# A change to a kernel

A Trainium2 kernel in raw Bass. Each change is traced through the code before it is run; then its result is given, and at the end why.

## The inputs

From the reference program:

~~~python
kernel_name = 'mk_flamingo_gated_d2_seqx_r8_b89a95'
~~~

The reference program's inputs, by name, type and shape:

~~~text
x: float32 [4, 512, 128]
ctx_1024: float32 [4, 77, 128]
g_xattn: float32 [2]
g_ffn: float32 [2]
L0_ffn_router_w: float32 [128, 64]
L0_ffn_shared_gate_w: float32 [128, 64]
L0_ffn_shared_up_w: float32 [128, 64]
L0_ffn_shared_down_w: float32 [64, 128]
L0_ffn_expert_gate_k: float32 [64, 128, 64]
L0_ffn_expert_up_k: float32 [64, 128, 64]
L0_ffn_expert_down_k: float32 [64, 64, 128]
L1_xattn_Wq: float32 [128, 128]
L1_xattn_bq: float32 [128]
L1_xattn_Wk: float32 [128, 128]
L1_xattn_bk: float32 [128]
L1_xattn_Wv: float32 [128, 128]
L1_xattn_bv: float32 [128]
L1_xattn_Wo: float32 [128, 128]
L1_xattn_bo: float32 [128]
L1_ffn_gate_w: float32 [8, 128]
L1_ffn_wg: float32 [8, 344, 128]
L1_ffn_wu: float32 [8, 344, 128]
L1_ffn_wd: float32 [8, 128, 344]
L1_ffn_swg: float32 [344, 128]
L1_ffn_swu: float32 [344, 128]
L1_ffn_swd: float32 [128, 344]
~~~

## The kernel

This version passes the check below. Parts that the changes do not touch are left out, as marked.

~~~python
from contextlib import ExitStack
import concourse.bass as bass
import concourse.mybir as mybir
from concourse.alu_op_type import AluOpType as ALU
F32 = mybir.dt.float32
F32R = mybir.dt.float32r
F16 = mybir.dt.float16
U32 = mybir.dt.uint32
I32 = mybir.dt.int32
ACT = mybir.ActivationFunctionType
AX_X = mybir.AxisListType.X
P = 128
# ... lines 13 to 16 left out
def program(nc, x, ctx_1024, g_xattn, g_ffn, r0_w, sg0, su0, sd0, eg0, eu0, ed0,
# ... lines 18 to 24 left out
    CH, CW = 15, 35
    COLS = CH * CW
    PAD = COLS - S
    HALF = (KEYS + 1) // 2
# ... lines 29 to 31 left out
    SLOTS = HALF + CH - 1
    MEET = HALF - 1
    FIRST_SLOT = [0, 64]
    LSLOT = 64 + SLOTS + 1
    LANE = LSLOT * CW
    ON_LANE = SLOTS * CW
    assert 2 * HALF - KEYS in (0, 1) and HALF <= DIST_ROWS and 16 * B == 64
    def lanes(d, b):
        return slice(64 * d + 16 * b, 64 * d + 16 * b + CH)
    def columns(c):
        return min(CW, S - CW * c)
# ... lines 43 to 53 left out
    ROUTE1_TILES = [slice(0, TILES - TPB), slice(TILES - TPB, TILES), slice(0, TILES)]
# ... lines 55 to 79 left out
    with ctx:
        def sb(name, shape, dt=F32):
            return ctx.enter_context(nc.sbuf_tensor(name, shape, dt))
        def sem(name):
            return ctx.enter_context(nc.semaphore(name))
# ... lines 85 to 89 left out
        scr_d = nc.dram_tensor("scr_d", (B, CH, LSLOT, CW), F32).ap()
# ... lines 91 to 95 left out
        scr_on = nc.dram_tensor("scr_on", (2, B, CH + 1, SLOTS, CW), F32).ap()
# ... lines 97 to 124 left out
        lane_columns = sb("lane_columns", [P, CW + 1])
# ... lines 126 to 189 left out
        dl = view([SLOTS, CW])
        rst = view([SLOTS + 1, CW + 1])
        MST = 16
        assert SLOTS - MST <= MEET
        mst = view([MST, CW])
        lg = view([SLOTS + 1, 2, CW], F16)
        mark[0] = 0
        pmask = view([B, COLS + PAD])
        qex = view([SLOTS + 1, CW + 1])
        pair = view([SLOTS + 1, CW], F16)
        thr = view([SLOTS + 1, CW], F16)
        ent = view([SLOTS + 1, CW], F16)
        on = view([SLOTS, CW])
        PIECE, AHEAD = 4, 16
        PIECES = [(SLOTS - PIECE * (g + 1), SLOTS - PIECE * g) for g in range(SLOTS // PIECE - 1)]
        PIECES.append((0, PIECES[-1][0]))
        ON_PARTS = [(25, SLOTS), (13, 25), (0, 13)]
        ON_PIECES = [1 + [p[0] for p in PIECES].index(first) for first, last in ON_PARTS]
# ... lines 208 to 260 left out
        s_xT = sem("xT_ready")
        s_logit = sem("router_logits")
        s_score = sem("router_scores")
        s_rsub = sem("router_shifted")
        s_rexp = sem("router_exp")
        s_rcp = sem("router_sums_inverted")
        s_dif = sem("router_chosen_scores")
        s_sel = sem("router_chosen_weights")
        s_wt = sem("router_weights_ready")
        s_mst = [sem(f"mask0_stored{b}") for b in range(B)] + [sem("mask1_stored")]
        s_pin = [sem(f"prep_loaded{j}") for j in range(2)]
        s_pzero = sem("prep_zeroed")
        s_pt = sem("prep_transposed")
        s_pout = sem("prep_copied")
        s_pst = [sem(f"prep_stored{j}") for j in range(2)]
        FF = [dict((n, sem(f"ff{f}_{n}")) for n in (
            "whi", "wlo", "gate", "up", "silu", "t", "act", "ahi", "alo", "down", "yT", "back")) for f in range(2)]
        FF_RAW = [[sem(f"ff{f}_raw_loaded{j}") for j in range(2)] for f in range(2)]
        FF_MASK = [[sem(f"ff{f}_mask_loaded{j}") for j in range(2)] for f in range(2)]
        s_mask1 = [sem(f"ff0_group1_mask_loaded{b}") for b in range(B)]
        RAW_DMAS, MASK_DMAS = [4, 1], 2
        def raw_loaded(f, g):
            return 16 * RAW_DMAS[f] * (g // 2 + 1)
        def mask_loaded(half):
            return 16 * MASK_DMAS * half
        def products(f, u):
            return u - CHUNKS * SHARED[f]
        s_x = [sem(f"x_loaded{b}") for b in range(B)]
        s_ctx = sem("ctx_loaded")
        s_crev = sem("ctx_reversed")
        s_cz = sem("ctx_padding_zeroed")
        s_lt = sem("lane_table_product")
        s_lc = sem("lane_table_copied")
        s_lane = sem("lane_columns_ready")
        s_meet = sem("meeting_sums")
        s_mcol = sem("meeting_column")
        s_mrep = sem("meeting_column_by_lane")
        s_gate = sem("gates_loaded")
        s_zero = sem("scratch_zeroed")
        s_pool = sem("pool_step")
        s_dve = sem("dve_step")
        s_act = sem("act_step")
        s_bn = sem("ln_var_ready")
        s_std = sem("ln_std_ready")
        s_rstd = sem("ln_rstd_ready")
        s_xn = sem("xn_ready_dve")
        s_xnp = sem("xn_ready_pool")
        s_xt = sem("xn_transposed")
        s_xhi = sem("xn_hi_ready")
        s_sq = sem("xn_squared")
        s_xlo = sem("xn_lo_ready_dve")
        s_xlp = sem("xn_lo_ready_pool")
        s_ct = sem("ctx_transposed")
        s_ctn = sem("ctxT_scaled")
        s_ab = sem("dist_products")
        s_aa = sem("ctx_squared_sums")
        s_d2 = sem("dist_squared")
        s_root = sem("dist_root")
        s_dist = sem("dist_ready")
        s_blank = sem("lanes_blank")
        s_dst = [sem(f"dist_stored{b}") for b in range(B)]
        s_dst2 = [sem(f"dist_later_stored{d}") for d in range(2)]
        s_dld = sem("dist_lanes")
        s_dld2 = sem("dist_later_lanes")
        s_upper = sem("wave_upper")
        s_scan = sem("wave_row")
        s_steps = sem("wave_steps")
        s_pair = sem("back_pairs")
        s_exit = sem("back_exits")
        s_ent = sem("back_entries")
        s_on = sem("path_cells")
        s_onst = [sem(f"path_stored{d}") for d in range(2)]
        s_path = [sem(f"path_rows{d}") for d in range(2)]
        s_xa = sem("aligned_sum")
        s_upd = sem("x_updated")
        s_out = sem("out_stored")
        x_t = x.rearrange("b (q p) h -> b p q h", p=P)
        out_t = out.rearrange("b (q p) h -> b p q h", p=P)
        def at(t, offset, ap):
            return bass.AP(tensor=t.tensor, offset=t.offset + offset, ap=ap)
        def sl(b):
            return slice(S * b, S * (b + 1))
        def wait_low(engine, k, b):
            pool_before = POOL_LOW * min(max(k - 1, 0), 2)
            if k in (1, 2) and b < POOL_LOW:
                engine.wait_ge(s_xlp, pool_before + b + 1)
            else:
                engine.wait_ge(s_xlo, B * (k - 1) + b + 1 - pool_before - (POOL_LOW if k in (1, 2) else 0))
        def query_bank(n):
            return ps[4 + n % 2]
        def turn_bank(k, b):
            return ps[(b, b % 2, b % 2, max(b - 1, 0))[k]]
        def score_bank(j):
            return bank_quad[:, 2 * (j % 3) - 2:2 * (j % 3)] if j < 7 and j % 3 else bank_pair
        def dist_bank(b):
            return ps[B + b]
        def logit_bank(f, b):
            E = EXPERTS[f]
            bank, col = (2 + b % 2, 0) if f == 0 else (3, b * TPB * E)
            return ps[bank][:, col:col + TPB * E].rearrange("p (t e) -> p t e", e=E)
        def prep_rows(first, last):
            found = []
            for m, (shared, experts) in enumerate(((swg1, wg1), (swu1, wu1))):
                if first < I1:
                    n = min(last, I1) - first
                    found.append((slice(0, n), m, shared[first:first + n, :]))
                if last > I1:
                    n = max(first, I1)
                    found.append((slice(n - first, last - first), m, experts.rearrange("e i h -> (e i) h")[n - I1:last - I1, :]))
            return found
        def store_dist(engine, d, b, first, last, stored):
            rows = slice(64 * d + first, 64 * d + last)
            engine.dma_start(at(scr_d[b], rows.start * CW, [[CW, last - first], [LANE + CW, CH], [1, CW]]),
                             d2[rows, b, :].rearrange("i (c w) -> i c w", w=CW)).then_inc(stored, 16)
        def load_lanes(engine, d, b, first, last, loaded):
            engine.dma_start(dl[lanes(d, b), first:last].rearrange("c s w -> c (s w)"),
                             scr_d[b, :, FIRST_SLOT[d] + first:FIRST_SLOT[d] + last].rearrange("c s w -> c (s w)")).then_inc(loaded, 16)
        def later_rows(engine, d):
            engine.wait_ge(s_zero, 16 * -(-LSLOT // SLOTS))
            engine.wait_ge(s_dist, B)
            for b in range(B):
                store_dist(engine, d, b, FIRST_ROWS, DIST_ROWS, s_dst2[d])
        def later_lanes(engine, d):
            for b in range(B):
                engine.wait_ge(s_dst[b], 32)
            engine.wait_ge(s_dst2[d], 16 * B)
            for b in range(B):
                load_lanes(engine, d, b, FIRST_ROWS, SLOTS, s_dld2)
        def lanes_laid(engine):
            engine.wait_ge(s_dld, 16 * 2 * B)
        def store_path(engine, part, d):
            first, last = ON_PARTS[part]
            engine.wait_ge(s_on, 2 * ON_PIECES[part])
            engine.dma_start(scr_on[d, :, :, first:last, :].rearrange("b c s w -> (b c) (s w)"),
                             on[64 * d:64 * (d + 1), first:last].rearrange("c s w -> c (s w)")).then_inc(s_onst[d], 16)
        def load_path(engine, part, d):
            first, last = ON_PARTS[part][0], (HALF, LOWER)[d] if part == 0 else ON_PARTS[part][1]
            engine.wait_ge(s_onst[d], 16 * (part + 1))
            for b in range(B):
                cells = pmask[64 * d + first:64 * d + last, b, PAD * (1 - d):PAD * (1 - d) + COLS].rearrange("i (c w) -> i c w", w=CW)
# ... lines 401 to 406 stand in the diff
                engine.wait_ge(s_pt, g - 1)
            if r1 - r0 < P:
                engine.wait_ge(s_pzero, 1)
            for rows, m, src in prep_rows(r0, r1):
                engine.dma_start(prep_in[rows, j, P * m:P * (m + 1)], src).then_inc(s_pin[j], 16)
            at_row = 0
            for e, i, n in pieces(r0, r1):
                wd = swd1 if e < 0 else wd1[e]
                engine.dma_start(prep_in[:, j, DOWN + at_row:DOWN + at_row + n], wd[:, i:i + n]).then_inc(s_pin[j], 16)
                at_row += n
        def prep_span(g):
            return P * g, min(P * (g + 1), I1 * (E1 + 1))
        block = ctx.enter_context(nc.Block())
        POOL_CONST = 25
        @block.sync
        def _(sp):
            for b in range(B):
                sp.dma_start(x_res[:, TPB * b:TPB * (b + 1), :], x_t[b]).then_inc(s_x[b], 16)
                if b == 0:
                    sp.wait_ge(s_cz, 2)
                    sp.dma_start(ctx_sb[0:HALF], ctx_1024[:, 0:HALF].rearrange("b k d -> k b d")).then_inc(s_ctx, 16)
            sp.dma_start(gates[:, 0:2], g_xattn.partition_broadcast(P)).then_inc(s_gate, 16)
            sp.dma_start(gates[:, 2:4], g_ffn.partition_broadcast(P)).then_inc(s_gate, 16)
            sp.dma_start(router[0][:], r0_w).then_inc(s_rw[0], 16)
            for m, w in enumerate((Wq, Wk, Wv, Wo)):
                sp.dma_start(w4[:, m, :], w).then_inc(s_aw, 16)
            for m, v in enumerate((bq, bk)):
                sp.dma_start(bias2[:, m:m + 1], v.rearrange("(p o) -> p o", o=1)).then_inc(s_aw, 16)
            sp.dma_start(bv_row[:], bv.rearrange("(o p) -> o p", o=1)).then_inc(s_aw, 16)
            sp.dma_start(bo_all[:], bo.partition_broadcast(P)).then_inc(s_aw, 16)
            sp.dma_start(router1_rows[:], r1_w).then_inc(s_rw[1], 16)
            sp.wait_ge(s_pool, 2)
            sp.dma_start(scr_one.rearrange("(p c) -> p c", c=P), ones[0:TOK // P, :]).then_inc(s_one, 16)
            sp.dma_start(w_raw[:, 0, 0:I0], sg0).then_inc(FF_RAW[0][0], 16)
            sp.dma_start(w_raw[:, 0, UP:UP + I0], su0).then_inc(FF_RAW[0][0], 16)
            for k in range(2):
                sp.dma_start(w_raw[k * I0 // 2:(k + 1) * I0 // 2, 0, DOWN:DOWN + P],
                             sd0[k * I0 // 2:(k + 1) * I0 // 2]).then_inc(FF_RAW[0][0], 16)
            def raw0(g, j):
                r = bass.ds(g - 1, 1)
                dst = w_raw[:, j, 0:DOWN].rearrange("p (m k i) -> p m k i", m=2, k=2)
                for m, w in enumerate((eg0, eu0)):
                    src = w.rearrange("(k r) h i -> r h k i", k=2)[r].rearrange("a h k i -> (a h) k i")
                    sp.dma_start(dst[:, m], src).then_inc(FF_RAW[0][j], 16)
                for k in range(2):
                    src = ed0[32 * k:32 * (k + 1)][r].rearrange("a i h -> (a i) h")
                    sp.dma_start(w_raw[I0 * k:I0 * (k + 1), j, DOWN:DOWN + P], src).then_inc(FF_RAW[0][j], 16)
            raw0(1, 1)
            for g in range(2):
                load_prep(sp, g, *prep_span(g))
            sp.wait_ge(s_blank, 1)
            for first in range(0, LSLOT, SLOTS):
                n = min(SLOTS, LSLOT - first)
                sp.dma_start(scr_d[:, :, first:first + n].rearrange("b c s w -> (b c) (s w)"),
                             dl[0:B * CH, 0:n].rearrange("p s w -> p (s w)")).then_inc(s_zero, 16)
            sp.wait_ge(s_zero, 16 * -(-LSLOT // SLOTS))
            for b in range(B):
                sp.wait_ge(s_dist, b + 1)
                for d in range(2):
                    store_dist(sp, d, b, 0, FIRST_ROWS, s_dst[b])
                if b >= 1:
                    sp.wait_ge(s_dst[b - 1], 32)
                    for d in range(2):
                        load_lanes(sp, d, b - 1, 0, FIRST_ROWS, s_dld)
            sp.wait_ge(s_dst[B - 1], 32)
            for d in range(2):
                load_lanes(sp, d, B - 1, 0, FIRST_ROWS, s_dld)
            later_rows(sp, 0)
# ... lines 475 to 480 left out
            for part in range(1, len(ON_PARTS)):
                store_path(sp, part, 0)
                load_path(sp, part, 0)
# ... lines 484 to 515 left out
            for b in range(B):
# ... lines 517 to 519 left out
                mask0(1, 1, slice(b, b + 1), s_mask1[b])
            mask0(2, 0, slice(0, B), FF_MASK[0][0])
            with sp.Fori(0, (GROUPS[0] - PEEL) // 2) as t:
                for jj in range(2):
# ... lines 524 to 527 left out
                    mask0(g, j, slice(0, B), FF_MASK[0][j])
# ... lines 529 to 553 left out
        def _(pool):
            for p0 in (32, 96):
                nc.gpsimd.memset(ctx_sb[p0:p0 + 32], 0.0).then_inc(s_cz, 1)
            pool.wait_ge(s_cz, 2)
            nc.gpsimd.memset(w_raw[:, 0, :], 0.0).then_inc(s_pool, 1)
            nc.gpsimd.memset(ones[:], 1.0).then_inc(s_pool, 1)
            pool.wait_ge(s_pool, 2)
            nc.gpsimd.affine_select(out=ident[:], in_=ones[:], compare_op=ALU.is_equal, fill=0.0, base=0,
                                    pattern=[[-1, P]], channel_multiplier=1).then_inc(s_pool, 1)
            nc.gpsimd.iota(iota_e[:], pattern=[[1, E1]], base=0, channel_multiplier=0,
                           allow_small_or_imprecise_dtypes=True).then_inc(s_pool, 1)
            nc.gpsimd.affine_select(out=headmask[:], in_=ones[:, 0:HEADS], compare_op=ALU.is_ge, fill=0.0, base=0,
                                    pattern=[[-HD, HEADS]], channel_multiplier=1).then_inc(s_pool, 1)
            pool.wait_ge(s_pool, 5)
            nc.gpsimd.affine_select(out=headmask[:], in_=headmask[:], compare_op=ALU.is_ge, fill=0.0, base=HD - 1,
                                    pattern=[[HD, HEADS]], channel_multiplier=-1).then_inc(s_pool, 1)
            head_of_key = key_head[:].rearrange("p c (i d) -> p c i d", d=HD)
            nc.gpsimd.affine_select(out=head_of_key, in_=ones[:, 0:RCH * RROWS].rearrange("p (c i d) -> p c i d", c=RCH, d=HD),
                                    compare_op=ALU.is_ge, fill=0.0, base=0,
                                    pattern=[[P, RCH], [-KEYS, RHEADS], [0, HD]], channel_multiplier=1).then_inc(s_pool, 1)
            pool.wait_ge(s_pool, 7)
            nc.gpsimd.affine_select(out=head_of_key, in_=head_of_key, compare_op=ALU.is_ge, fill=0.0, base=KEYS - 1,
                                    pattern=[[-P, RCH], [KEYS, RHEADS], [0, HD]], channel_multiplier=-1).then_inc(s_pool, 1)
            nc.gpsimd.memset(rst[:, 0, :], BIG).then_inc(s_pool, 1)
            nc.gpsimd.memset(minus_ones[:], -1.0).then_inc(s_pool, 1)
            nc.gpsimd.memset(d2[:, :, S:COLS], 0.0).then_inc(s_pool, 1)
            nc.gpsimd.iota(lane_columns[:], pattern=[[1, CW + 1]], base=0, channel_multiplier=0,
                           allow_small_or_imprecise_dtypes=True).then_inc(s_pool, 1)
            pool.wait_ge(s_pool, 12)
            nc.gpsimd.affine_select(out=repeat_lane[:].rearrange("p (d b c) -> p d b c", d=2, b=B),
                                    in_=ones[0:32].rearrange("p (d b c) -> p d b c", d=2, b=B), compare_op=ALU.is_equal,
                                    fill=0.0, base=0, pattern=[[-16, 2], [0, B], [-1, 16]], channel_multiplier=1).then_inc(s_pool, 1)
            nc.gpsimd.affine_select(out=meet_pick[:], in_=minus_ones[:, 0:2 * CH * B].rearrange("p (d c b) -> p d c b", d=2, c=CH),
                                    compare_op=ALU.is_equal, fill=0.0, base=0,
                                    pattern=[[-64, 2], [-1, CH], [-16, B]], channel_multiplier=1).then_inc(s_pool, 1)
            for d, signs in enumerate((ones, minus_ones)):
                nc.gpsimd.affine_select(out=meet_batch[:, 64 * d:64 * (d + 1)].rearrange("p (b c) -> p b c", b=B),
                                        in_=signs[0:B, 0:64].rearrange("p (b c) -> p b c", b=B), compare_op=ALU.is_equal, fill=0.0,
                                        base=0, pattern=[[-1, B], [0, 16]], channel_multiplier=1).then_inc(s_pool, 1)
            def lane_constants(rows, first, left_from):
                nc.gpsimd.affine_select(out=by_lane[rows, CORNER:CORNER + 1], in_=rst[rows, 0, 0:1], compare_op=ALU.is_ge, fill=0.0,
                                        base=-first - 1, pattern=[[0, 1]], channel_multiplier=1).then_inc(s_pool, 1)
                nc.gpsimd.iota(by_lane[rows, BASE:BASE + 1], pattern=[[0, 1]], base=-CW * first - (S - 1 if first else 0),
                               channel_multiplier=CW, allow_small_or_imprecise_dtypes=True).then_inc(s_pool, 1)
                for col, base in ((UP_VALID, first), (LEFT_VALID, left_from)):
                    nc.gpsimd.affine_select(out=by_lane[rows, col:col + CH], in_=ones[rows, 0:CH], compare_op=ALU.is_ge, fill=1e6,
                                            base=-base, pattern=[[-1, CH]], channel_multiplier=1).then_inc(s_pool, 1)
            lane_constants(slice(0, 32), 16, 17)
            pool.wait_ge(s_pool, 20)
            lane_constants(slice(0, 16), 0, 0)
            pool.wait_ge(s_pool, 24)
            def attention_prep():
                pool.wait_ge(s_khi, 1)
                nc.gpsimd.tensor_tensor(wq_lo[:], w4[:, 0, :], wq_hi[:].bitcast(F32), ALU.subtract).then_inc(s_wql, 1)
                nc.gpsimd.tensor_tensor(kT_lo[:], kT[:], kT_hi[:].bitcast(F32), ALU.subtract).then_inc(s_klo, 1)
            def normalise(k, b):
                pool.wait_ge(s_rstd, B * k + b + 1)
                for t in range(TPB * b + ND, TPB * (b + 1)):
                    nc.gpsimd.tensor_scalar(xn[:, t, :], x_res[:, t, :], mv[:, t, 0:1], rstd[:, 3, t:t + 1],
                                            ALU.subtract, ALU.mult).then_inc(s_xnp, 1)
            def low(k, b):
                pool.wait_ge(s_xhi, B * k + b + 1)
                nc.gpsimd.tensor_tensor(xn_lo[:, sl(b)], xT[:, sl(b)], xn_hi[:, sl(b)].bitcast(F32),
                                        ALU.subtract).then_inc(s_xlp, 1)
            def norm(k):
                for b in range(B + 1):
                    if b < B:
                        normalise(k, b)
                    if k in (1, 2) and 1 <= b <= POOL_LOW:
                        low(k, b - 1)
            norm(0)
# ... lines 625 to 630 stand in the diff
                nc.gpsimd.tensor_scalar(bo_all[:], bo_all[:], tgate[:, 1:2], None, ALU.mult).then_inc(s_gbo, 1)
                pool.wait_ge(s_gbo, 1)
                pool.wait_ge(s_xn, 3 * B * ND)
                for b in range(B):
                    xb = x_res[:, TPB * b:TPB * (b + 1), :]
                    nc.gpsimd.tensor_tensor(xb, xb, bo_all[:].unsqueeze(1).broadcast_to([P, TPB, P]), ALU.add).then_inc(s_bias, 1)
            def route0(b):
                tiles = slice(TPB * b, TPB * (b + 1))
                pool.wait_ge(s_rcp, b + 1)
                nc.gpsimd.tensor_tensor(rest[0][:, tiles, :], aff[0][:, tiles, :], rest[0][:, tiles, :],
                                        ALU.subtract).then_inc(s_dif, 1)
                pool.wait_ge(s_dif, b + 1)
                for k in range(2):
                    ins = nc.gpsimd.tensor_tensor(wsel[0][:, b, TPB * k:TPB * (k + 1), :], rest[0][:, tiles, 32 * k:32 * (k + 1)],
                                                  rsum[:, 2, tiles].unsqueeze(2).broadcast_to([P, TPB, 32]), ALU.mult)
                ins.then_inc(s_sel, 1)
            def feed_forward(f):
                def unit(g, k):
                    u = CHUNKS * g + k
                    pool.wait_ge(FF[f]["ahi"], u + 1)
                    if not (isinstance(g, int) and u < 2):
                        pool.wait_ge(FF[f]["down"], u - 1)
                    nc.gpsimd.tensor_tensor(act_lo[:, k % 2, :], act_a[:, k % 2, :], act_hi[:, k % 2, :].bitcast(F32),
                                            ALU.subtract).then_inc(FF[f]["alo"], 1)
                for u in range(CHUNKS * PEEL):
                    if f == 0 and u == 0:
                        for b in range(B):
                            route0(b)
                    unit(u // CHUNKS, u % CHUNKS)
                with pool.Fori(0, LOOPS[f]) as t:
                    for u in range(BODY * CHUNKS):
                        unit(BODY * t + PEEL + u // CHUNKS, u % CHUNKS)
                for u in range(CHUNKS * (GROUPS[f] - REST), CHUNKS * GROUPS[f]):
                    unit(u // CHUNKS, u % CHUNKS)
            norm(1)
            feed_forward(0)
            norm(2)
            attention()
            norm(3)
            feed_forward(1)
        @block.scalar
        def _(act):
            def context():
                act.wait_ge(s_ct, 1)
                turned = ps[6].rearrange("p (b r) -> p b r", b=B)
                nc.scalar.activation(ctxT_neg[:], turned, ACT.Copy, scale=-2.0).then_inc(s_ctn, 1)
                for first, rows in ((0, slice(0, HALF)), (HALF, slice(64, 64 + LOWER))):
                    n = rows.stop - rows.start
                    nc.scalar.activation(ctxT[:, :, first:first + n], turned[:, :, rows], ACT.Copy).then_inc(s_ctn, 1)
            def lane_tables():
                act.wait_ge(s_lt, 1)
                nc.scalar.activation(lane_table[:], ps[7][:, 0:TABLE], ACT.Copy).then_inc(s_lc, 1)
                nc.scalar.activation(rst[:, 0, 0:1], ps[7][:, CORNER:CORNER + 1], ACT.Copy).then_inc(s_lane, 1)
            def root(k, b):
                act.wait_ge(s_bn, B * k + b + 1)
                tiles = slice(TPB * b, TPB * (b + 1))
                nc.scalar.activation(std[:, tiles], veps[:, tiles], ACT.Sqrt).then_inc(s_std, 1)
            def high(k, b):
                act.wait_ge(s_xt, B * k + b + 1)
                bank = turn_bank(k, b)
                if k == 0:
                    nc.scalar.activation(xT0[:, b, :], bank[:], ACT.Copy).then_inc(s_xhi, 1)
                    if b >= 2:
                        act.wait_ge(s_ab, b - 1)
                    nc.scalar.activation(sq[:, b % 2, :], bank[:], ACT.Square).then_inc(s_sq, 1)
                else:
                    if k >= 1:
                        nc.scalar.activation(xT[:, sl(b)], bank[:], ACT.Copy).then_inc(s_xT, 1)
# ... lines 699 to 732 left out
            nc.scalar.activation(dl, ones[:, 0:CW].unsqueeze(1).broadcast_to([P, SLOTS, CW]), ACT.Copy, scale=0.0).then_inc(s_blank, 1)
# ... lines 734 to 760 left out
            def value_block(c, i):
                rows = slice(0, CHUNK_ROWS[c])
# ... lines 763 to 801 left out
            for part in range(1, len(ON_PARTS)):
                store_path(act, part, 1)
                load_path(act, part, 1)
# ... lines 805 to 807 left out
            def exp1(part):
                act.wait_ge(s_rsub, part + 1)
                nc.scalar.activation(rest[1][:, ROUTE1_TILES[part], :], rest[1][:, ROUTE1_TILES[part], :], ACT.Exp).then_inc(s_rexp, 1)
# ... lines 811 to 850 left out
            def attention():
                def exp(u, c):
                    n = RCH * u + c
                    rows = slice(0, CHUNK_ROWS[c])
# ... lines 855 to 893 left out
        def _(pe):
# ... lines 895 to 943 left out
            def meet(c):
                pe.wait_ge(s_scan, MEET + c + 1)
                n, first = columns(c), CW * c
# ... lines 947 to 976 left out
            for d in range(2):
                pe.wait_ge(s_path[d], 16 * B * len(ON_PARTS))
            rows = slice(0, 64 + LOWER)
# ... lines 980 to 988 left out
            def query(n):
# ... lines 990 to 993 left out
                tok = slice(512 * n, 512 * (n + 1))
                three_pass(query_bank(n)[:], wq_hi[:], wq_lo[:], xn_hi[:, tok], xn_lo[:, tok]).then_inc(s_qp, 1)
            def logits(f, b):
# ... lines 997 to 999 left out
                for q in range(TPB):
                    tok = slice(S * b + P * q, S * b + P * (q + 1))
# ... lines 1002 to 1011 left out
            def attention():
                pe.wait_ge(s_kbd, RHEADS)
                pe.wait_ge(s_hm, RHEADS)
                def group(r):
                    return slice(RROWS * r, RROWS * (r + 1))
                def scores(j):
                    i, half = j // 2, j % 2
                    b, tok = i // TPB, slice(P * i, P * (i + 1))
# ... lines 1020 to 1022 left out
                    for n, (q_all, k_all) in enumerate(((xn_hi, kbd_hi), (xn_lo, kbd_hi), (xn_hi, kbd_lo))):
                        for r in range(2):
                            rows = group(2 * half + r)
# ... lines 1026 to 1034 left out
                def scores_by_key(u, c):
                    n, rows_out = RCH * u + c, CHUNK_ROWS[c]
                    b, tok = u // UPB, slice(UTOK * u, UTOK * (u + 1))
# ... lines 1038 to 1099 left out
            def feed_forward(f):
                units = CHUNKS * GROUPS[f]
                def gate_up(g, k, j):
# ... lines 1103 to 1107 left out
                    tok = slice(512 * k, 512 * (k + 1))
# ... lines 1109 to 1185 left out
        def _(dve):
# ... lines 1187 to 1195 left out
            def rsqrt(b, part):
                tiles = slice(TPB * b, TPB * (b + 1))
                if part == 0:
# ... lines 1199 to 1206 left out
                else:
# ... lines 1208 to 1213 left out
                    last = nc.vector.scalar_tensor_tensor(rstd[:, 3 if part == 3 else 0, tiles], rstd[:, 2, tiles], 1.5,
                                                          rstd[:, 0, tiles], ALU.add, ALU.mult)
                    if part == 3:
# ... lines 1217 to 1219 left out
            def normalise(k, b):
                dve.wait_ge(s_rstd, B * k + b + 1)
                for t in range(TPB * b, TPB * b + ND):
                    nc.vector.tensor_scalar(xn[:, t, :], x_res[:, t, :], mv[:, t, 0:1], rstd[:, 3, t:t + 1],
                                            ALU.subtract, ALU.mult).then_inc(s_xn, 1)
            def low(k, b):
                dve.wait_ge(s_xhi, B * k + b + 1)
                nc.vector.tensor_tensor(xn_lo[:, sl(b)], xT[:, sl(b)], xn_hi[:, sl(b)].bitcast(F32),
                                        ALU.subtract).then_inc(s_xlo, 1)
# ... lines 1229 to 1231 left out
            def query(n):
                dve.wait_ge(s_qhi, n + 1)
                tok = slice(512 * n, 512 * (n + 1))
                nc.vector.scalar_tensor_tensor(xn_lo[:, tok], query_bank(n)[:], bias2[:, 0:1], xn_hi[:, tok].bitcast(F32),
                                               ALU.add, ALU.subtract).then_inc(s_qlo, 1)
            def norm(k, ready):
                for b in range(B + 1):
                    p = b - 1
                    new, old = slice(TPB * b, TPB * (b + 1)), slice(TPB * p, TPB * (p + 1))
# ... lines 1241 to 1290 left out
                dve.wait_ge(s_x[b], 16)
            norm(0, loaded)
            settle()
            def corrected(b):
                dve.wait_ge(s_root, b + 1)
                rows = slice(0, KROWS)
                inv = done(nc.vector.tensor_scalar(dinv[rows, b, :].bitcast(I32), droot[rows, b, :].bitcast(I32), -1, HALF_OVER,
                                                   ALU.mult, ALU.add))
                inv = done(nc.vector.tensor_tensor(d2[rows, b, 0:S], d2[rows, b, 0:S], droot2[rows, b, :], ALU.subtract))
                after(inv)
                done(nc.vector.tensor_tensor(d2[rows, b, 0:S], d2[rows, b, 0:S], dinv[rows, b, :], ALU.mult))
                settle()
                nc.vector.tensor_tensor(d2[rows, b, 0:S], d2[rows, b, 0:S], droot[rows, b, :], ALU.add).then_inc(s_dist, 1)
            for b in range(B):
                corrected(b)
            dve.wait_ge(s_pool, POOL_CONST)
            nc.vector.tensor_reduce(rowmask[:], headmask[:].rearrange("p (r h) -> p h r", h=RHEADS), AX_X, ALU.add).then_inc(s_rm, 1)
            units = ident[:].rearrange("p (r a h) -> p r a h", r=RG, h=RHEADS)
            minus = done(nc.vector.scalar_tensor_tensor(minus_sum[:], units[:, :, 0, :], -1.0, units[:, :, 1, :],
                                                        ALU.mult, ALU.subtract))
            after(minus)
            nc.vector.tensor_reduce(minus_row[:], minus_sum[:].rearrange("p r h -> p h r"), AX_X, ALU.add).then_inc(s_rm, 1)
            def first_lo(f):
                for g in range(2):
                    dve.wait_ge(FF[f]["whi"], g + 1)
                    nc.vector.tensor_tensor(w_lo[:, g, :], w_raw[:, g, :], w_hi[:, g, :].bitcast(F32),
                                            ALU.subtract).then_inc(FF[f]["wlo"], 1)
            shift = [15] + list(range(CH)) + [31] + list(range(16, 16 + CH))
            shift[15], shift[31] = 15, 31
            def valid(kind, s):
                return lane_table[:, kind + s - MEET:kind + s - MEET + 1]
            def left_steps(s):
                left, least = rst[:, s + 1, 0:CW], mst[:, s % MST, :]
                if s < MEET:
                    nc.vector.tensor_tensor(lg[:, s, 0, :], left, least, ALU.is_lt).then_inc(s_steps, 1)
                else:
                    nc.vector.scalar_tensor_tensor(lg[:, s, 0, :], left, valid(LEFT_VALID, s), least, ALU.mult,
                                                   ALU.is_lt).then_inc(s_steps, 1)
            dve.wait_ge(s_lane, 1)
            for s in range(SLOTS):
                if s >= 1:
                    dve.wait_ge(s_scan, s)
                prev, cur = rst[:, s, :], rst[:, s + 1, :]
                if s == 0:
                    lanes_laid(dve)
                if s == FIRST_ROWS:
                    dve.wait_ge(s_dld2, 16 * 2 * B)
                if s >= MST:
                    dve.wait_ge(s_steps, s - MST + 1)
                nc.vector.stream_shuffle(cur[:, 0:1], prev[:, CW:CW + 1], shift)
                nc.vector.tensor_tensor(mst[:, s % MST, :], prev[:, 1:CW + 1], prev[:, 0:CW], ALU.min).then_inc(s_upper, 1)
                if s <= MEET:
                    nc.vector.tensor_tensor(lg[:, s, 1, :], prev[:, 0:CW], prev[:, 1:CW + 1], ALU.is_le)
                else:
                    nc.vector.scalar_tensor_tensor(lg[:, s, 1, :], prev[:, 0:CW], valid(UP_VALID, s), prev[:, 1:CW + 1],
                                                   ALU.mult, ALU.is_le)
                dve.wait_ge(s_upper, s + 1)
                nc.vector.tensor_tensor_scan(cur[:, 1:CW + 1], mst[:, s % MST, :], dl[:, s, :], cur[:, 0:1],
                                             ALU.min, ALU.add).then_inc(s_scan, 1)
                if s >= 1:
                    left_steps(s - 1)
                if s == CH:
                    done(nc.vector.memset(lg[:, SLOTS, :, :], 0.0))
            dve.wait_ge(s_scan, SLOTS)
            left_steps(SLOTS - 1)
            def thresholds(s0, s1):
                nc.vector.scalar_tensor_tensor(thr[:, s0:s1, :], lg[:, s0:s1, 0, :], 2.0, lg[:, s0 + 1:s1 + 1, 1, :],
                                               ALU.mult, ALU.max)
# ... lines 1359 to 1371 stand in the diff
                settle()
                done(nc.vector.max_index(meet_index[:], meet_top[:], ps[0][0:B, :]))
                settle()
                nc.vector.tensor_copy(meet_col[:], meet_index[:, 0:1]).then_inc(s_mcol, 1)
                dve.wait_ge(s_steps, SLOTS)
                thresholds(SLOTS - AHEAD, SLOTS)
                dve.wait_ge(s_pool, POOL_CONST)
                dve.wait_ge(s_mrep, 1)
                done(nc.vector.tensor_scalar(qex[:, SLOTS, :], lane_columns[:], ps[0][:, 0:1], None, ALU.is_le))
                settle()
            back = list(range(1, 16)) + [15] + list(range(17, 32)) + [31]
            meeting()
            for k in range(SLOTS):
                slot = SLOTS - 1 - k
                if k >= 1:
                    dve.wait_ge(s_exit, k)
                nc.vector.stream_shuffle(qex[:, slot, CW:CW + 1], qex[:, slot + 1, 0:1], back)
                nc.vector.tensor_tensor(pair[:, slot, :], qex[:, slot + 1, 0:CW], qex[:, slot + 1, 1:CW + 1],
                                        ALU.add).then_inc(s_pair, 1)
                dve.wait_ge(s_pair, k + 1)
                nc.vector.tensor_tensor_scan(qex[:, slot, 0:CW][:, ::-1], pair[:, slot, :][:, ::-1], thr[:, slot, :][:, ::-1],
                                             qex[:, slot, CW:CW + 1], ALU.add, ALU.is_gt).then_inc(s_exit, 1)
                if k % PIECE == 0 and slot + 1 - AHEAD > 0:
# ... lines 1395 to 1406 stand in the diff
                update(b, 0)
            def add_ffn(f):
                def add(n):
                    dve.wait_ge(FF[f]["back"], n + 1)
                    update(n, 2 + f)
                return add
            def route0(b):
                tiles = slice(TPB * b, TPB * (b + 1))
                dve.wait_ge(s_score, b + 1)
                for t in range(TILES)[tiles]:
                    best = done(nc.vector.max(top8[:, t, :], aff[0][:, t, :]))
                after(best)
                total = done(nc.vector.tensor_reduce(rsum[:, 0, tiles], top8[:, tiles, :], AX_X, ALU.add))
                for t in range(TILES)[tiles]:
                    done(nc.vector.match_replace(rest[0][:, t, :], top8[:, t, :], aff[0][:, t, :], 0.0))
                after(total)
                total = done(nc.vector.tensor_scalar(rsum[:, 1, tiles], rsum[:, 0, tiles], 1e-9, None, ALU.add))
                after(total)
                nc.vector.reciprocal(rsum[:, 2, tiles], rsum[:, 1, tiles]).then_inc(s_rcp, 1)
            def turn0(b):
                dve.wait_ge(s_sel, b + 1)
                nc.vector.transpose(wT[0][:, b].rearrange("p t c -> p (t c)"),
                                    wsel[0][:, b].rearrange("p t c -> p (t c)")).then_inc(s_wt, 1)
            def route1(part, step):
                E = E1
                tiles = ROUTE1_TILES[part]
                n = tiles.stop - tiles.start
                sc, ex = aff[1][:, tiles, :], rest[1][:, tiles, :]
                hits = [h[:, tiles, :] for h in hit]
                def by_tile(col):
                    return rsum[:, col, tiles].unsqueeze(2).broadcast_to([P, n, E])
                if step == 0:
                    dve.wait_ge(s_logit, 2 * B)
                    lo = ps[3][:, E * tiles.start:E * tiles.stop].rearrange("p (t e) -> p t e", e=E)
                    most = done(nc.vector.tensor_reduce(rsum[:, 0, tiles], lo, AX_X, ALU.max))
                    after(most)
                    nc.vector.tensor_tensor(ex, lo, by_tile(0), ALU.subtract).then_inc(s_rsub, 1)
                if step == 1:
                    dve.wait_ge(s_rexp, 2)
                    done(nc.vector.tensor_reduce(rsum[:, 1, tiles], ex, AX_X, ALU.add))
                    settle()
                    done(nc.vector.reciprocal(rsum[:, 2, tiles], rsum[:, 1, tiles]))
                    settle()
                    done(nc.vector.tensor_tensor(sc, ex, by_tile(2), ALU.mult))
                if step == 2:
                    settle()
                    for t in range(TILES)[tiles]:
                        done(nc.vector.max(top8[:, t, :], aff[1][:, t, :]))
                if step == 3:
                    settle()
                    for t in range(TILES)[tiles]:
                        done(nc.vector.max_index(topi[:, t, :], top8[:, t, :], aff[1][:, t, :]))
                    done(nc.vector.tensor_tensor(rsum[:, 0, tiles], top8[:, tiles, 0], top8[:, tiles, 1], ALU.add))
                    settle()
                    done(nc.vector.tensor_scalar(rsum[:, 1, tiles], rsum[:, 0, tiles], 1e-20, None, ALU.add))
                    done(nc.vector.tensor_copy(topf[:, tiles, :], topi[:, tiles, :]))
                    settle()
                    done(nc.vector.reciprocal(rsum[:, 2, tiles], rsum[:, 1, tiles]))
                if step == 4:
                    settle()
                    for c in range(2):
                        done(nc.vector.tensor_tensor(hits[c], iota_e[:].unsqueeze(1).broadcast_to([P, n, E]),
                                                     topf[:, tiles, c:c + 1].broadcast_to([P, n, E]), ALU.is_equal))
                    done(nc.vector.tensor_tensor(ex, sc, by_tile(2), ALU.mult))
                    settle()
                    done(nc.vector.tensor_tensor(hits[0], hits[0], hits[1], ALU.add))
                    settle()
                    done(nc.vector.tensor_tensor(wsel[1][:, tiles, 0:E], ex, hits[0], ALU.mult))
# ... lines 1475 to 1478 left out
            def attention():
                def most_of(j):
                    i, half = j // 2, j % 2
                    u, t = i // PAIR, i % PAIR
                    dve.wait_ge(s_sc, j + 1)
                    out_j = most[:, u % 2, t, 8 * half:8 * (half + 1)].rearrange("p (r h) -> p r h", r=2)
                    nc.vector.tensor_reduce(out_j, score_bank(j)[:, :, 0:RCOLS].rearrange("p r (h k) -> p r h k", k=KEYS),
                                            AX_X, ALU.max).then_inc(s_mx, 1)
                def split_most(u):
# ... lines 1488 to 1496 left out
                    nc.vector.tensor_tensor(rows[:, :, :, 1, :], all_heads, rows[:, :, :, 0, :].bitcast(F32),
                                            ALU.subtract).then_inc(s_msp, 1)
                def invert(u, half):
                    cols = slice(P * half, P * (half + 1))
# ... lines 1501 to 1528 left out
                for u in range(UNITS):
# ... lines 1530 to 1543 left out
                    if u == 6:
                        for part in range(4):
                            rsqrt(1, part)
# ... lines 1547 to 1562 left out
                for part in range(4):
                    rsqrt(2, part)
# ... lines 1565 to 1568 left out
                for half in range(2):
                    invert(UNITS - 1, half)
# ... lines 1571 to 1575 left out
                for part in range(4):
                    rsqrt(B - 1, part)
                normalise(3, B - 1)
            def feed_forward(f):
                def split_lo(g, j):
                    dve.wait_ge(FF[f]["whi"], g + 1)
                    nc.vector.tensor_tensor(w_lo[:, j, :], w_raw[:, j, :], w_hi[:, j, :].bitcast(F32),
                                            ALU.subtract).then_inc(FF[f]["wlo"], 1)
                def unit(g, k, j, half, last=False):
# ... lines 1585 to 1599 left out
                    elif k == 0:
                        dve.wait_ge(FF_MASK[f][j], mask_loaded(half))
# ... lines 1602 to 1606 left out
                for g in range(PEEL):
                    for k in range(CHUNKS):
# ... lines 1609 to 1618 left out
                        if f == 1 and u in ROUTE1_BEFORE:
                            for part, step in ROUTE1_BEFORE[u]:
                                route1(part, step)
# ... lines 1622 to 1657 left out
~~~

## The check

Each version is built for the chip and then run in the instruction-level simulator with its race detector on. The run must end, and the outputs must be finite and agree with the reference within bounds. A version can fail by a data race, a semaphore race, a deadlock, NaN or inf, wrong values, a read of memory that it has not written, or a refusal by the build. The simulator fills memory that was never written with NaN and refuses most reads of bytes that still belong to an earlier tile. The race detector takes semaphore waits and drains, with what follows from them, as order. Queue order serves between TensorE's matmuls and transposes, except in the row-tile case below; on another engine it does not order a compute instruction's write after an earlier compute instruction's read, whatever the distance. It also counts as data races, when nothing orders them, two engines on one PSUM bank and 32-partition quadrant, reads included; two matmuls from different row tiles of one tiling mode into one bank and quadrant; and two Pool instructions in which different Q7 cores both read or both write the same 16 partitions, the cores being counted from each operand's start partition. A wait on an engine's compute instruction covers its earlier compute instructions. Most reads of SBUF or PSUM bytes last written under another tensor's name are refused, padding included.

## Change 1, to the kernel above

~~~diff
--- before.py
+++ after.py
@@ -401,6 +401,12 @@
                 engine.dma_start(cells if d == 0 else cells[:, ::-1, :],
                                  at(scr_on[d, b], first * CW,
                                     [[CW, last - first], [ON_LANE + CW, CH], [1, CW]])).then_inc(s_path[d], 16)
+        def cells(engine, g):
+            s0, s1 = PIECES[g]
+            for d in range(2):
+                half = slice(64 * d, 64 * (d + 1))
+                out_half = on[half, s0:s1, :] if d == 0 else on[half, s0:s1, ::-1]
+                engine.tensor_tensor(out_half, ent[half, s0:s1, :], qex[half, s0:s1, 1:CW + 1], ALU.subtract).then_inc(s_on, 1)
         def load_prep(engine, g, r0, r1):
             j = g % 2
             if g >= 2:
@@ -625,6 +631,10 @@
             pool.wait_ge(s_lc, 1)
             nc.gpsimd.tensor_scalar(lane_columns[:], lane_columns[:], lane_table[:, BASE:BASE + 1], None, ALU.add).then_inc(s_pool, 1)
             attention_prep()
+            for g in range(len(PIECES) - 1):
+                pool.wait_ge(s_ent, g + 1)
+                cells(nc.gpsimd, g)
+            pool.wait_ge(s_on, 2 * len(PIECES))
             def attention():
                 pool.wait_ge(s_aw, 16 * 8)
                 pool.wait_ge(s_tg, 1)
@@ -1359,13 +1369,6 @@
             def entries(g):
                 s0, s1 = PIECES[g]
                 nc.vector.tensor_tensor(ent[:, s0:s1, :], pair[:, s0:s1, :], lg[:, s0 + 1:s1 + 1, 1, :], ALU.is_gt).then_inc(s_ent, 1)
-            def cells(g):
-                s0, s1 = PIECES[g]
-                dve.wait_ge(s_ent, g + 1)
-                for d in range(2):
-                    half = slice(64 * d, 64 * (d + 1))
-                    out_half = on[half, s0:s1, :] if d == 0 else on[half, s0:s1, ::-1]
-                    nc.vector.tensor_tensor(out_half, ent[half, s0:s1, :], qex[half, s0:s1, 1:CW + 1], ALU.subtract).then_inc(s_on, 1)
             def meeting():
                 dve.wait_ge(s_meet, CH)
                 done(nc.vector.max(meet_top[:], ps[0][0:B, :]))
@@ -1395,12 +1398,11 @@
                     thresholds(max(slot + 1 - AHEAD - PIECE, 0), slot + 1 - AHEAD)
                 if k % PIECE == 1 and k > PIECE:
                     entries(k // PIECE - 1)
-                if k % PIECE == 2 and k > PIECE:
-                    cells(k // PIECE - 1)
             dve.wait_ge(s_exit, SLOTS)
-            for g in range((SLOTS - 3) // PIECE, len(PIECES)):
+            for g in range((SLOTS - 2) // PIECE, len(PIECES)):
                 entries(g)
-                cells(g)
+            dve.wait_ge(s_ent, len(PIECES))
+            cells(nc.vector, len(PIECES) - 1)
             first_lo(0)
             def add_aligned(b):
                 dve.wait_ge(s_xa, b + 1)
~~~

### Trace

1. The diff, hunk by hunk.
- Hunk 1: `cells(engine, g)` becomes a shared helper. It reads `ent` and `qex`, writes `on` in two 64-partition halves, and increments `s_on` once per half. The inner `s_ent` wait is gone.
- Hunk 2: Pool, after `attention_prep()`, loops over all pieces but the last with `pool.wait_ge(s_ent, g + 1)`, then waits `s_on >= 2 * len(PIECES)`.
- Hunk 3: the DVE-local `cells` is removed, with its `dve.wait_ge(s_ent, g + 1)`.
- Hunk 4: the in-loop `cells` call goes. The tail starts at `(SLOTS - 2) // PIECE`. DVE waits `s_ent >= len(PIECES)` and computes only the last piece.

2. Sizes. `KEYS` is left out. `ON_PARTS` needs 25 to be a piece start, so `SLOTS = 29 + 4g`. As an illustration, KEYS = 77 gives HALF = 39, SLOTS = 53 and MEET = 38, which fits `assert SLOTS - MST <= MEET` (37 <= 38). PIECES then has 53 // 4 - 1 = 12 entries, (49,53) down to (5,9), plus (0,5): 13 pieces. Starts 25, 13 and 0 are pieces 6, 9 and 12, so `ON_PIECES = [7, 10, 13]` and the `store_path` thresholds are 14, 20 and 26. For the other values of `SLOTS` of this form the last entry is still `len(PIECES)` and the earlier two are smaller, since 25 and 13 are not the last piece's start.

3. Are all entries still made once? In the loop `k % 4 == 1 and k > 4` gives k = 5 (g = 0), 9 (g = 1), ..., 49 (g = 11). The tail range is 51 // 4 = 12 to 13, so g = 12. All 13 are covered. Cells: Pool does g = 0..11, DVE does g = 12. The index arithmetic is right.

4. Are Pool's reads ready? For g = 0 the slots are 49..52, that is k = 0..3. At k = 5 DVE has executed `dve.wait_ge(s_exit, k)` with 5, so those scans are complete before `entries(0)` issues. The `stream_shuffle` writing column CW precedes each scan and is covered by the same wait. Pool's `s_ent >= 1` then covers `ent` and, through it, `qex[:, 49:53, 1:CW+1]`. A middle piece, g = 6 with slots 25..28, is k = 24..27; `entries(6)` comes at k = 29 after `s_exit >= 29`. For the DVE tail, `s_exit >= SLOTS` and `s_ent >= 13` cover slots 0..4. No read-before-write remains here.

5. Is the operand form legal on Pool? `ent` is fp16, `qex` and `on` are fp32, all views used as SBUF operands; no PSUM is touched. Subtraction of 0/1 flags against exits is elementwise, which the Trainium skill lists GPSIMD as able to do, only slower than VectorE. The reversed innermost step on `on` is a free-dimension step. Both inputs start at the same partition. Values are as before.

6. Can Pool's write of `on` hit older bytes through the aliasing of the `view` layout? The offsets are partly unseen. DVE's own uses of the first layout that could underlie `on` are older than `entries`, and Pool waits on that. The meeting products are covered through `s_meet` and `s_mrep`. Nothing printed shows a new conflict.

7. Q7 core ownership. A half at partition 64 counts cores from 64, so core 0 serves 64..79, whereas a full 128-partition Pool instruction has core 4 there. The two halves of one piece touch disjoint partitions, and repeated pieces use the same cores, so they agree with each other. After the loop, `pool.wait_ge(s_on, 2 * len(PIECES))` separates them from later full-width Pool work: 26 needs all 24 Pool increments plus DVE's two. Before the loop stand the full-width `wq_lo` and `kT_lo` subtractions. Are they complete before the first half at 64? Pool itself waits only `s_ent`; the printed DVE chain contains no wait on `s_wql` or `s_klo`. An order could arise through PE and `s_meet` or `s_mrep`, but PE's lines ahead of `meet` are left out. This is an open possibility of a data race.

8. Deadlock? DVE needs nothing from `s_on` before its last cells, so Pool cannot block it there. Pool needs `s_khi` in `attention_prep`, whose producer is left out; if it came after a path store on the same queue a cycle would appear. The printed lines do not show one. The final Pool wait is met by DVE after its own back pass.

9. Now `s_on` itself. Previously all 26 increments came from one engine in piece order, so 14 meant pieces 0..6 done. Now there are two sources: Pool adds 24, DVE adds 2 for the last piece. The waits are `engine.wait_ge(s_on, 2 * ON_PIECES[part])` with 14, 20 and 26. Is DVE's pair ordered after Pool's first 14 or 20? DVE reaches it after `dve.wait_ge(s_exit, SLOTS)` and `dve.wait_ge(s_ent, len(PIECES))`, both of which are DVE's own semaphores. DVE never waits on `s_on` or any Pool completion after the cells begin. Pool may lag in its own loop over the pieces.

10. Follow a slow Pool: Pool has finished pieces 0..5, so `s_on` = 12; DVE finishes the last piece and adds 2, making 14. `store_path` part 0 is released and its DMA reads `on[.., 25:SLOTS]` while piece 6 (25..28) is unwritten. Likewise at 18 + 2 = 20 part 1 reads slots 13..16 too early. Only 26 is unambiguous. On a fast Pool the value 14 is reached by Pool alone, yet no wait rules the other case out. The Trainium skill's DMA page describes the same arithmetic for two sources sharing one semaphore: increments of a later one can fill the count of an earlier one.

11. Does some other edge save it? For 14 to be safe, DVE's last cells would have to follow Pool's piece 6. The tail shown between `s_exit` and `cells(nc.vector, ...)` has only `entries` and the `s_ent` wait. None exists, and both sides of this are printed.

12. Weighing. Index coverage, operand readiness and the final Pool wait hold. The Pool core conflict of step 7 and the cycle of step 8 depend on lines left out. The mixed increments on `s_on` are certain from the printed code on every schedule: intermediate waits of 14 and 20 can be met by either Pool's or DVE's increments. A stale DMA read of `on` would follow from the same flaw, but the semaphore is its root. The forecast is a semaphore race on `s_on`.

Verdict before the run: it fails with a semaphore race (chance of passing: 9 in 100).

### Result

The version failed with a semaphore race.

~~~text
SemaphoreRace: DVE (I-5614) increments semaphore 245:path_cells from 24 to 25 and is not ordered after SP (I-225)'s wait for it >= 14, which can be met by Pool (I-551) (incremented it to 1), Pool (I-552) (incremented it to 2), Pool (I-554) (incremented it to 3), Pool (I-555) (incremented it to 4), Pool (I-557) (incremented it to 5), Pool (I-558) (incremented it to 6), Pool (I-560) (incremented it to 7), Pool (I-561) (incremented it to 8), Pool (I-563) (incremented it to 9), Pool (I-564) (incremented it to 10), Pool (I-566) (incremented it to 11), Pool (I-567) (incremented it to 12), Pool (I-569) (incremented it to 13), Pool (I-570) (incremented it to 14) and also by Pool (I-551) (incremented it to 1), Pool (I-552) (incremented it to 2), Pool (I-554) (incremented it to 3), Pool (I-555) (incremented it to 4), Pool (I-557) (incremented it to 5), Pool (I-558) (incremented it to 6), Pool (I-5
~~~

## Trying a fix

Steps 9 and 10 found this fault. SP (I-225) is part 0's wait for 14, counting Pool's increments 1 to 14; DVE (I-5614), raising 24 to 25, is the last piece's first half. DVE must wait for Pool's 24 first. The message is cut after its second list begins.

~~~diff
--- before.py
+++ after.py
@@ -1403,4 +1403,5 @@
                 entries(g)
             dve.wait_ge(s_ent, len(PIECES))
+            dve.wait_ge(s_on, 2 * (len(PIECES) - 1))
             cells(nc.vector, len(PIECES) - 1)
             first_lo(0)
~~~

Only Pool can raise s_on to 24, so DVE's two increments come after every increment that the waits for 14 and 20 count, and 26 still means all pieces. The new risk is a cycle if s_khi depends on later DVE work; it is likely produced earlier. The Q7 core conflict of step 7 stays possible, but no message shows it. Chance of passing: 80 in 100.

The patched version passed the check.

The run confirms that `dve.wait_ge(s_on, 2 * (len(PIECES) - 1))` cures the race with no deadlock; the patched version was not run on a chip. The forecast's "likely produced earlier" for `s_khi` guessed at left-out lines; the run showed no cycle. With the wait, DVE's last cells and `first_lo(0)` follow all of Pool's cells. The try's "must wait for Pool's 24" is stricter than the rule: waiting for 20 would already protect both intermediate thresholds.

## Why change 1 failed

In the kernel before the change, DVE alone incremented `s_on`, in piece order, so each threshold in `store_path` named one set of pieces.

The deciding rule, which the check applies to a wait for at least a count, is that where all increments are equal, as here, an increment which the wait did not count must be ordered after the wait or after the increments that it counted. DVE's last pair had neither order.

A chip could be harmed (not run): the engines are unsynchronised, so a Pool that is slow in its loop over the pieces could let the DMA store slots 25 to 28 of `on` unwritten.

The trace in hindsight. The forecast was right, and by the real cause: steps 9 to 11 decided it. Recounted, 13 pieces, 24 + 2 increments, thresholds 14, 20 and 26, and the cases 12 + 2 and 18 + 2 all hold. One sentence of step 9 is too wide: DVE does wait on Pool later, at `dve.wait_ge(s_sel, b + 1)` in `turn0`, but that stands after its last cells, so the conclusion holds.

Step 2's sizes came from an illustrative KEYS, but the message's 14 and 24 agree with them. Step 6 leaned on a left-out layout, and steps 7 and 8 left a Q7 core conflict and a cycle through `s_khi` open. The patched version keeps Pool's order and the views, and adds a DVE wait on Pool, and it passed, so none of these doubts is a fault in the simulator; a chip was not run.

To carry over. When part of a loop's work moves to a second engine that increments the same semaphore by the same amount, check every intermediate threshold: each increment that the wait does not count must be ordered after the wait or after the increments that it counts. An ordering edge can give this, or a semaphore per engine can keep the counts apart.
